# Renumbering of the neighbour codes in the sparse list builder, with the pad rows moved to the front of the gather table

A Trainium2 kernel in raw Bass, reviewed for correctness before it was run.

## The reference

~~~python
import numpy as np
import jax
import jax.numpy as jnp
def _softmax(x, axis=-1):
    return jax.nn.softmax(x, axis=axis)
def _gelu(x):
    return jax.nn.gelu(x, approximate=True)
def _silu(x):
    return jax.nn.silu(x)
def _sigmoid(x):
    return jax.nn.sigmoid(x)
def _layernorm(x, axis=-1, eps=1e-5):
    m = jnp.mean(x, axis=axis, keepdims=True)
    v = jnp.var(x, axis=axis, keepdims=True)
    return (x - m) / jnp.sqrt(v + eps)
def _scatter_add(tgt, idx, src, axis=0):
    return tgt.at[idx].add(src)
def _segment_sum(src, seg, n):
    return jax.ops.segment_sum(src, seg, n)
kernel_name = 'mk_adj_preln_d1_adj_256_b18c82'
def setup_inputs(seed: int = 0):
    np.random.seed(seed)
    _w = jnp.asarray
    def _rec_inputs():
        import jax
        import jax.numpy as jnp
        _gk = jax.random.key(seed)
        x = -0.000929 + 1 * jax.random.normal(jax.random.fold_in(_gk, 1), (8192, 256), jnp.float32)
        _w = (1.0 + jnp.arange(8192, dtype=jnp.float32)) ** -0.5
        _w = _w / _w.mean()
        _pij = jnp.clip(0.00195312 * _w[:, None] * _w[None, :], 0.0, 1.0)
        _a = jax.random.uniform(jax.random.fold_in(_gk, 2), (8192, 8192)) < _pij
        _a = jnp.logical_or(_a, jnp.eye(8192, dtype=bool))
        _af = _a.astype(jnp.float32)
        _af = _af * jax.random.uniform(jax.random.fold_in(_gk, 3), (8192, 8192), jnp.float32, 0.05, 1)
        adj = _af
        return x, adj
    x, adj = _rec_inputs()
    def _L0_gnn_setup():
        import jax, jax.numpy as jnp
        import numpy as np
        N = 4096
        IN = 256
        H = 8
        D = 32
        ALPHA = 0.2
        key = jax.random.key(seed)
        ks = jax.random.split(key, 9)
        xav = lambda k, sh: jax.random.normal(k, sh, jnp.float32) * np.float32(np.sqrt(2.0 / (sh[0] + sh[-1])))
        return {'x': jax.random.normal(ks[0], (N, IN), jnp.float32), 'adj_matrix': jax.random.uniform(ks[1], (N, N), jnp.float32), 'W': xav(ks[2], (H * D, IN)), 'We': xav(ks[3], (H, 1)), 'be': jnp.zeros((H,), jnp.float32), 'a_src': xav(ks[4], (H, D)), 'a_dst': xav(ks[5], (H, D)), 'Wr': xav(ks[6], (H * D, IN)), 'br': jnp.zeros((H * D,), jnp.float32)}
    _L0_gnn_all = _L0_gnn_setup()
    _L0_gnn_in = {k: v for k, v in _L0_gnn_all.items() if k in ('W', 'We', 'be', 'a_src', 'a_dst', 'Wr', 'br', )}
    del _L0_gnn_all
    return {
        "x": x,
        "adj": adj,
        "L0_gnn_W": _L0_gnn_in["W"],
        "L0_gnn_We": _L0_gnn_in["We"],
        "L0_gnn_be": _L0_gnn_in["be"],
        "L0_gnn_a_src": _L0_gnn_in["a_src"],
        "L0_gnn_a_dst": _L0_gnn_in["a_dst"],
        "L0_gnn_Wr": _L0_gnn_in["Wr"],
        "L0_gnn_br": _L0_gnn_in["br"],
    }
def reference(x, adj, L0_gnn_W, L0_gnn_We, L0_gnn_be, L0_gnn_a_src, L0_gnn_a_dst, L0_gnn_Wr, L0_gnn_br):
    import jax
    import jax.numpy as jnp
    def _L0_gnn_ref(x, adj_matrix, W, We, be, a_src, a_dst, Wr, br):
        import jax, jax.numpy as jnp
        import numpy as np
        N = 4096
        IN = 256
        H = 8
        D = 32
        ALPHA = 0.2
        n = x.shape[0]
        h = (x @ W.T).reshape(n, H, D)
        s_src = jnp.einsum('nhd,hd->nh', h, a_src)
        s_dst = jnp.einsum('nhd,hd->nh', h, a_dst)
        attn = s_src[:, None, :] + s_dst[None, :, :]
        attn = attn + adj_matrix[:, :, None] * We[:, 0] + be
        mask = (adj_matrix > 0)[:, :, None]
        attn = jnp.where(mask, attn, -jnp.inf)
        attn = jax.nn.leaky_relu(attn, ALPHA)
        attn = jax.nn.softmax(attn, axis=1)
        h_out = jnp.einsum('ijh,jhd->ihd', attn, h).reshape(n, H * D)
        return h_out + x @ Wr.T + br
    h = jnp.maximum(_layernorm(x, axis=-1), 0.0)
    x = x + _L0_gnn_ref(h, adj, L0_gnn_W, L0_gnn_We, L0_gnn_be, L0_gnn_a_src, L0_gnn_a_dst, L0_gnn_Wr, L0_gnn_br)
    return x
_drawn_inputs = setup_inputs
def setup_inputs(seed=0):
    import zlib
    import numpy as np
    out = dict(_drawn_inputs(seed))
    spreads = {'L0_gnn_be': (0.0, 2.0), 'L0_gnn_br': (0.0, 0.1)}
    factors = {'L0_gnn_We': 2.95, 'L0_gnn_a_src': 2.996}
    for name, (base, spread) in spreads.items():
        noise = np.random.default_rng([zlib.crc32(name.encode()), seed]).standard_normal(out[name].shape)
        drawn = base * np.exp(spread * noise) if base else spread * noise
        out[name] = jnp.asarray(drawn.astype(out[name].dtype))
    for name, factor in factors.items():
        out[name] = (out[name] * factor).astype(out[name].dtype)
    return out
~~~

## The kernel before

This version produced NaN or inf:

~~~text
NonfiniteError: work has 26 nan elements, 0.056423611111111105%
~~~

Parts that the change does not touch are left out, as marked.

~~~python
from contextlib import ExitStack
import numpy as np
import concourse.bass as bass
from concourse import mybir
ALU = mybir.AluOpType
ACT = mybir.ActivationFunctionType
F32 = mybir.dt.float32
U32 = mybir.dt.uint32
I32 = mybir.dt.int32
AX_X = mybir.AxisListType.X
P = 128
N = 8192
IN = 256
H = 8
D = 32
HD = H * D
TILES = N // P
UNITS = TILES // 2
ROW = HD + H
ALPHA = 0.2
EPS = 1e-5
NEG = -1e30
PAD = 8
JBITS = 17
LOW = (1 << JBITS) - 1
GSLOTS = 86
LANES = 4
PIECES = 8
PIECE = N // PIECES
FIRST = 1
HEAD = 10
CODE = N
GROUPS = ((4, (50, 32, 28, 24)),
          (8, (36, 26, 24, 22, 20, 18, 17, 15)),
          (16, (29, 20, 18, 16, 15, 14, 13, 11)),
          (24, (25, 17, 15, 14, 13, 12, 11, 9)),
          (32, (22, 15, 14, 13, 12, 11, 10, 8)),
          (40, (23, 15, 13, 12, 10, 9, 8, 7)),
          (48, (23, 13, 12, 11, 10, 9, 8, 7)),
          (56, (20, 13, 11, 10, 9, 8, 7, 6)))
DIRECT = (75, 61, 58)
SEGS = {1: (45, 2.2), 2: (30, 1.8), 3: (22, 1.8), 8: (18, 1.6), 14: (14, 1.8), 32: (9, 1.8)}
FOUND = (4, 7, 10, 12, 15, 16, 18, 20, 21, 22)
LEAD = 13
GMAX = max(len(ks) for _, ks in GROUPS)
KLIST = max(ks[0] for _, ks in GROUPS)
KMAX = 8 * (max(DIRECT) // 8 + 1)
VMAX = 8 * max(n for n, _ in SEGS.values())
WIDE = max(len(ks) * (HEAD + 2 * ks[0]) for _, ks in GROUPS)
RANKS = max(len(ks) * (ks[0] + 1) for _, ks in GROUPS)
OUTS = 4
LATE = 3
GROUP = 8
HALF = N // 2
class Source:
    def __init__(self, t, K, group, place):
        self.t, self.K, self.group, self.place = t, K, group, place
        self.segs, self.power = SEGS[max(a for a in SEGS if a <= t)]
        self.rounds = K // 8 + 1
class Unit:
    def __init__(self, u, K, source, group, place):
        self.u, self.K, self.source, self.group, self.place = u, K, source, group, place
        self.act_slots = K // 2 if K < 18 else 10 if K < 20 or K > 38 else 14 if K < 32 else 16
        self.parts = 2 if K < 30 else 3 if K < 40 else 8
    def dve_parts(self):
        n = self.K - self.act_slots
        cuts = [n * i // self.parts for i in range(self.parts + 1)]
        return list(zip(cuts[:-1], cuts[1:]))
    def slots(self, lo, hi):
        at, n = (self.ring + lo) % GSLOTS, hi - lo
        first = min(n, GSLOTS - at)
        return [(lo, at, first)] + ([(lo + first, 0, n - first)] if n > first else [])
    def slot(self, k):
        return self.slots(k, k + 1)[0][1]
class Group:
    def __init__(self, g, t0, ks):
        self.g, self.t0, self.ks, self.n, self.K = g, t0, ks, len(ks), ks[0]
        self.W, self.D = HEAD + 2 * ks[0], ks[0] + 1
        self.first = t0 - FIRST
        self.listed = t0 + self.n - FIRST
def plan():
    sources = [Source(FIRST + i, K, None, None) for i, K in enumerate(DIRECT)]
    units = [Unit(i, K, sources[i], None, None) for i, K in enumerate(DIRECT)]
    groups = []
    for g, (t0, ks) in enumerate(GROUPS):
        group = Group(g, t0, ks)
        groups.append(group)
        for i, K in enumerate(ks):
            sources.append(Source(t0 + i, group.K, group, i))
            units.append(Unit(len(units), K, None, group, i))
    found = [FOUND[u] if u < len(FOUND) else min(len(sources), u + LEAD) for u in range(len(units))]
    for group in groups:
        group.ranked_at = min(u for u in range(len(units)) if found[u] >= group.listed)
        group.dealt_after = min(max(group.ranked_at + 1, group.first - 3), group.first - 1)
        group.loaded_after = min(group.dealt_after + 1, group.first - 1)
    at, owner, part_sums, acts, issued = 0, [None] * GSLOTS, 0, 0, 0
    for un in units:
        un.ring = at
# ... lines 99 to 124 left out
def segments(n, power):
    bounds = [0]
    for s in range(1, n + 1):
        bounds.append(max(bounds[-1] + 8, int(round(N * (s / n) ** power))))
    return bounds
def gat_kernel(nc, x, adj, W, We, be, a_src, a_dst, Wr, br, out):
    table = nc.dram_tensor("table", (N + PAD, ROW), F32, kind="Internal").ap()
    resid = nc.dram_tensor("resid", (N, HD), F32, kind="Internal").ap()
    dst_rows = nc.dram_tensor("dst_rows", (H, N), F32, kind="Internal").ap()
    with ExitStack() as ctx:
        sources, units, groups, found = plan()
        lists = [nc.dram_tensor(f"lists{group.g}", (group.n * P, group.W), F32, kind="Internal").ap() for group in groups]
        def sb(name, shape, dt=F32):
            return ctx.enter_context(nc.sbuf_tensor(name, shape, dt))
        def sem(name):
            return ctx.enter_context(nc.semaphore(name))
        banks = ctx.enter_context(nc.psum_tensor("banks", [P, 8, 512], F32))
        ps_hnT = banks[:, 0:2, :].rearrange("p u (b n) -> p u b n", b=2)
        ps_hd = banks[:, 2:6, 0:ROW + H].rearrange("p (u b) n -> p u b n", u=2)
        ps_dst = banks[:, 2:6, 384:512].rearrange("p (u b) n -> p u b n", u=2)
        ps_res = banks[:, 6:8, :].rearrange("p u (b n) -> p u b n", b=2)
# ... lines 146 to 165 left out
        adj_sb = sb("adj_sb", [P, 2, N])
        arena = sb("arena", [P, GSLOTS * ROW + 4 * WIDE])
        gath = arena[:, 0:GSLOTS * ROW].rearrange("p (k r) -> p k r", r=ROW)
        stage, dealt = (arena[:, GSLOTS * ROW + i * 2 * WIDE:GSLOTS * ROW + (i + 1) * 2 * WIDE].rearrange(
            "p (b w) -> p b w", b=2) for i in range(2))
        work = sb("work", [P, max(5 * VMAX + 4 * KMAX, 2 * TILES * D)])
        val8, idx8, jpad, key_lo, key_hi = (work[:, i * VMAX:(i + 1) * VMAX] for i in range(5))
        idx8, jpad, key_lo, key_hi = (w.bitcast(U32) for w in (idx8, jpad, key_lo, key_hi))
        slot_lo, slot_hi = (work[:, 5 * VMAX + i * KMAX:5 * VMAX + (i + 1) * KMAX].bitcast(U32) for i in range(2))
        ahi = sb("ahi", [P, KMAX], U32)
        own = [sb(f"own{i}", [P, HEAD + 2 * K]) for i, K in enumerate(DIRECT)]
# ... lines 177 to 201 left out
        out_sb = w_flat[:, 0:OUTS * HD].rearrange("p (b n) -> p b n", n=HD)
        pad_row = prob[0:PAD, 0, 0:ROW]
        gflat = arena
        at = [0]
# ... lines 206 to 213 left out
        hnT = part(2 * 2 * IN).rearrange("p (u b n) -> p u b n", u=2, b=2)
        hd_sb = part(2 * 2 * (ROW + H)).rearrange("p (u b n) -> p u b n", u=2, b=2)
        rt_sb = part(2 * 2 * HD).rearrange("p (u b n) -> p u b n", u=2, b=2)
        dst_sb = part(2 * 2 * P).rearrange("p (u b n) -> p u b n", u=2, b=2)
# ... lines 218 to 220 left out
        sdev = part(4 * 2).rearrange("p (u b) -> p u b", u=4)
        assert at[0] <= GSLOTS * ROW
        bias_m = gflat[:, 0:N]
        dst_bc = gflat[:, N:2 * N]
# ... lines 225 to 238 left out
        S = {n: sem(n) for n in (
            "ones_set", "held", "ident_set", "blk_zero", "blk_in", "w_in", "small_in", "wt_done", "wt_copied",
            "x_in0", "x_in1", "x_in2", "x_in3", "x_free", "bn_done", "mv_done", "sd_done", "eps_set", "rstd_done", "hn_done", "hnT_ps", "hnT_done",
            "proj_done", "hd_copied", "dst_copied", "s_done", "res_done", "br_added",
            "hd_out0", "hd_out1", "res_out0", "res_out1", "dst_out0", "dst_out1", "pad_set", "pad_out", "base_set",
            "lower_set", "consts_set",
            "adj_in0", "adj_in1", "maxed", "scanned", "jshift", "masked_keys", "keyed", "sorted_",
            "dec", "decoded", "pre_done", "flag_a", "flag_b",
            "headed", "validated", "counted", "compared", "above_summed", "rank_ps", "rank_picked", "rank_added", "ranked",
            "over_a", "over_b", "over_c",
            "landed0", "landed1", "landed2", "landed3", "z1", "z2", "z3", "z_ready", "exped", "summed_p", "recip",
# ... lines 250 to 256 left out
        def flagged_tiles(eng, body):
            with eng.Fori(0, TILES // GROUP) as gr:
                some = eng.value_load(group_row[0:1, bass.ds(gr, 1)], min_val=0, max_val=1)
                with eng.If(some > 0):
                    with eng.Fori(0, GROUP) as r:
                        t = gr * GROUP + r
                        flag = eng.value_load(flag_row[0:1, bass.ds(t, 1)], min_val=0, max_val=1)
                        with eng.If(flag > 0):
                            body(eng, t)
# ... lines 266 to 269 left out
        def record(un):
            if un.group is None:
                return own[un.u][:, :]
            return dealt[:, un.group.g % 2, un.place * un.group.W:(un.place + 1) * un.group.W]
        def staged(so):
            if so.group is None:
                return own[so.t - FIRST][:, :]
            return stage[:, so.group.g % 2, so.place * so.group.W:(so.place + 1) * so.group.W]
        def pairs(rec, K):
            return rec[:, HEAD:HEAD + 2 * K].rearrange("p (k two) -> p k two", two=2)
        def listed(eng, un):
            if un.group is None:
                eng.wait_ge(S["decoded"], un.u + 1)
            else:
                landed(eng, un.group.load_seq + 1)
        load_adj = lambda t: adj[bass.ts(t, P), :]
        by_unit = lambda a, u: a[bass.ts(u, 2 * P), :].rearrange("(b p) n -> p b n", p=P)
        block = ctx.enter_context(nc.Block())
        @block.sync
        def _(sp):
            sp.dma_start(w_sb, W.rearrange("(q p) n -> p q n", p=P)).then_inc(S["w_in"], 16)
            sp.dma_start(wr_sb, Wr.rearrange("(q p) n -> p q n", p=P)).then_inc(S["w_in"], 16)
            sp.dma_start(br_all[:, :], br.partition_broadcast(P)).then_inc(S["small_in"], 16)
            sp.dma_start(be_all[:, :], be.partition_broadcast(P)).then_inc(S["small_in"], 16)
            sp.dma_start(we_all[:, :], We.rearrange("h a -> (h a)").partition_broadcast(P)).then_inc(S["small_in"], 16)
            sp.wait_ge(S["blk_zero"], 1)
            for q in range(2):
                for r in range(4):
                    h = 4 * q + r
                    for o, a in ((0, a_dst), (H, a_src)):
                        sp.dma_start(a_blk[D * r:D * r + D, q, o + h:o + h + 1],
                                     a[h, :].rearrange("(d a) -> d a", a=1)).then_inc(S["blk_in"], 16)
            with sp.Fori(0, UNITS // 4) as i:
                for q in range(4):
                    u = 4 * i + q
                    sp.wait_ge(S["x_free"], u + 1)
                    sp.dma_start(x_sb[:, q, :, :], by_unit(x, u)).then_inc(S[f"x_in{q}"], 16)
            for c, so in enumerate(sources):
                b = c % 2
                if c >= 2:
                    sp.wait_ge(S["scanned"], c - 1)
                for n in range(PIECES):
                    cols = slice(n * PIECE, (n + 1) * PIECE)
                    if n and so.t >= 16:
                        sp.wait_ge(S[f"adj_in{b}"], 16 * (c // 2 * PIECES + n))
                    sp.dma_start(adj_sb[:, b, cols], load_adj(so.t)[:, cols]).then_inc(S[f"adj_in{b}"], 16)
            sp.sem_inc(S["d_u1"], 2)
            done = sp.alloc_register("dense_sp")
            sp.reg_mov(done, 0)
            sp.wait_ge(S["gr_ready"], 1)
            def dense_tile(sp, t):
                    n = sp.snap(done)
                    sp.wait_ge(S["d_free"], n + 1)
                    sp.dma_start(a_t, load_adj(t)).then_inc(S["d_adj"], 16)
                    sp.dma_start(dres[:, :], resid[bass.ts(t, P), :]).then_inc(S["d_res"], 16)
                    with sp.Fori(0, H // 2) as hp:
                        for b in range(2):
                            g = n * H + hp * 2 + b
                            h = hp * 2 + b
                            for r in range(2):
                                sp.wait_ge(S["d_u1"], g * 2 + (r + 1))
                                sp.dma_start(dst_bc[:, r * HALF:(r + 1) * HALF],
                                             dst_rows[bass.ds(h, 1), r * HALF:(r + 1) * HALF].partition_broadcast(P)[:, 0, :]
                                             ).then_inc(S[f"d_dst{r}"], 16)
                            sp.wait_ge(S["d_pv"], g + 1)
                            sp.dma_start(h_sb[b][:, :].rearrange("p (c d) -> p c d", d=D),
                                         table[0:N, :].rearrange("(c p) r -> p c r", p=P)[:, :, bass.ts(h, D)]
                                         ).then_inc(S[f"d_h{b}"], 16)
                    sp.reg_add(done, done, 1)
            flagged_tiles(sp, dense_tile)
        @block.gpsimd
        def _(pool):
            pool.memset(ones[:, :], 1.0).then_inc(S["ones_set"], 1)
            pool.memset(eps[:, :], EPS).then_inc(S["eps_set"], 1)
            pool.memset(a_blk, 0.0).then_inc(S["blk_zero"], 1)
            pool.memset(flags[:, :], 1.0).then_inc(S["flag_init"], 1)
            for (n, power), base in seg_base.items():
                bounds = segments(n, power)
                for s in range(n):
                    last = pool.memset(base[:, 8 * s:8 * s + 8], float((bounds[s] + CODE) << JBITS))
            last.then_inc(S["base_set"], 1)
            pool.wait_ge(S["ones_set"], 1)
            pool.affine_select(out=ident[:, :], in_=ones[:, :], compare_op=ALU.is_equal, fill=0.0,
                               base=0, pattern=[[-1, P]], channel_multiplier=1).then_inc(S["ident_set"], 1)
            pool.affine_select(out=lower[:, :], in_=ones[:, :], compare_op=ALU.is_gt, fill=0.0,
                               base=0, pattern=[[1, P]], channel_multiplier=-1).then_inc(S["lower_set"], 1)
            pool.iota(ids[:, :], pattern=[[P, TILES]], base=0, channel_multiplier=1)
            pool.iota(numbers, pattern=[[1, KLIST + 1]], base=0, channel_multiplier=0,
                      allow_small_or_imprecise_dtypes=True)
            for group in groups:
                room = [P * sum(K > d for K in group.ks) for d in range(group.D)]
                edges = [d for d in range(group.D) if d == 0 or room[d] != room[d - 1]] + [group.D]
                for lo, hi in zip(edges[:-1], edges[1:]):
                    last = pool.memset(limits[:, group.g, lo:hi], float(room[lo]))
            last.then_inc(S["consts_set"], 1)
            pool.memset(pad_row[:, 0:HD], 0.0)
            pool.memset(pad_row[:, HD:ROW], NEG).then_inc(S["pad_set"], 1)
            pool.wait_ge(S["pad_set"], 1)
            pool.dma_start(table[N:N + PAD, :], pad_row).then_inc(S["pad_out"], 16)
            pool.wait_ge(S["small_in"], 48)
            with pool.Fori(0, UNITS // 2) as i:
                for q in range(2):
                    u = 2 * i + q
                    pool.wait_ge(S["hd_copied"], u + 1)
                    pool.dma_start(by_unit(table[0:N, :], u), hd_sb[:, q, :, 0:ROW]).then_inc(S[f"hd_out{q}"], 16)
                    pool.wait_ge(S["dst_copied"], u + 1)
                    pool.dma_start(dst_rows[:, bass.ts(u, 2 * P)].rearrange("h (b p) -> h b p", b=2),
                                   dst_sb[0:H, q, :, :]).then_inc(S[f"dst_out{q}"], 16)
                    pool.wait_ge(S["res_done"], u + 1)
                    nc.gpsimd.tensor_tensor(rt_sb[:, q, :, :], rt_sb[:, q, :, :],
                                            br_all[:, :].unsqueeze(1).to_broadcast([P, 2, HD]), ALU.add
                                            ).then_inc(S["br_added"], 1)
                    pool.wait_ge(S["br_added"], u + 1)
                    pool.dma_start(by_unit(resid, u), rt_sb[:, q, :, :]).then_inc(S[f"res_out{q}"], 16)
                    pool.dma_start(by_unit(out, u), rt_sb[:, q, :, :]).then_inc(S[f"res_out{q}"], 16)
            for b in range(2):
                for q, each in (("hd_out", 16), ("dst_out", 16), ("res_out", 32)):
                    pool.wait_ge(S[f"{q}{b}"], each * (UNITS // 2))
            pool.wait_ge(S["pad_out"], 16)
            def turn(seq):
                if seq >= LANES:
                    pool.wait_ge(S[f"landed{seq % LANES}"], 16 * (seq // LANES))
                return S[f"landed{seq % LANES}"]
            def gather(un):
                rec = pairs(record(un), un.K).bitcast(U32)
                listed(pool, un)
                waited = {"part_sum": 0, "tile_sum": 0}
                for k in range(un.K):
                    if un.free_at[k]:
                        summed, value = un.free_at[k]
                        if value > waited[summed]:
                            waited[summed] = value
                            pool.wait_ge(S[summed], value)
                    lane = turn(un.gather_seq + k)
                    pool.indirect_dma_start(
                        gath[:, un.slot(k), :], None, table[:, :],
                        bass.IndirectOffsetOnAxis(ap=rec[:, k, 0:1], axis=0),
                        bounds_check=N + PAD - 1, oob_is_err=False).then_inc(lane, 16)
            def store(un):
                pool.wait_ge(S["evac"], un.u + 1)
                lane = turn(un.store_seq)
                pool.indirect_dma_start(
                    out[:, :], bass.IndirectOffsetOnAxis(ap=record(un)[:, 0:1].bitcast(U32), axis=0),
                    out_sb[:, un.u % OUTS, :], None,
                    bounds_check=N - 1, oob_is_err=False, compute_op=ALU.add).then_inc(lane, 16)
            def deal(group):
                pool.wait_ge(S["ranked"], group.g + 1)
                for i in range(group.n):
                    lane = turn(group.deal_seq + i)
                    pool.indirect_dma_start(
                        lists[group.g][:, :], bass.IndirectOffsetOnAxis(ap=rank[:, group.g % 2, i:i + 1], axis=0),
                        stage[:, group.g % 2, i * group.W:(i + 1) * group.W], None,
                        bounds_check=group.n * P - 1, oob_is_err=False).then_inc(lane, 16)
            def load_dealt(group):
# ... lines 424 to 445 left out
        def _(dve):
# ... lines 447 to 473 left out
            def add_biases(u, q):
                dve.wait_ge(S["hd_copied"], u + 1)
                v.tensor_tensor(s_all[:, bass.ts(u, 2), :], hd_sb[:, q % 2, :, ROW:ROW + H],
                                be_all[:, :].unsqueeze(1).to_broadcast([P, 2, H]), ALU.add).then_inc(S["s_done"], 1)
                if not isinstance(u, int):
# ... lines 479 to 500 left out
            def find(c):
                so = sources[c]
                b, VN = c % 2, 8 * so.segs
                bounds = segments(so.segs, so.power)
                dve.wait_ge(S[f"adj_in{b}"], (c // 2 + 1) * 16 * PIECES)
                a = adj_sb[:, b, :]
                for s in range(so.segs):
                    last = v.max(val8[:, 8 * s:8 * s + 8], a[:, bounds[s]:bounds[s + 1]])
                last.then_inc(S["maxed"], 1)
                dve.wait_ge(S["maxed"], c + 1)
                for s in range(so.segs):
                    last = v.max_index(idx8[:, 8 * s:8 * s + 8], val8[:, 8 * s:8 * s + 8],
                                       a[:, bounds[s]:bounds[s + 1]])
                last.then_inc(S["scanned"], 1)
                v.tensor_reduce(flag8[:, :], val8[:, 0:VN].rearrange("p (s e) -> p s e", e=8)[:, :, 7],
                                AX_X, ALU.max).then_inc(S["flag_a"], 1)
                dve.wait_ge(S["scanned"], c + 1)
                v.scalar_tensor_tensor(out=jpad[:, 0:VN], in0=idx8[:, 0:VN], scalar=float(1 << JBITS),
                                       in1=seg_base[so.segs, so.power][:, :], op0=ALU.mult, op1=ALU.add
                                       ).then_inc(S["jshift"], 1)
                dve.wait_ge(S["jshift"], c + 1)
                v.scalar_tensor_tensor(out=jpad[:, 0:VN], in0=val8[:, 0:VN], scalar=0.0, in1=jpad[:, 0:VN],
                                       op0=ALU.is_gt, op1=ALU.mult).then_inc(S["masked_keys"], 1)
                dve.wait_ge(S["masked_keys"], c + 1)
                vb = val8[:, 0:VN].bitcast(U32)
                v.scalar_tensor_tensor(out=key_lo[:, 0:VN], in0=vb, scalar=LOW, in1=jpad[:, 0:VN],
                                       op0=ALU.bitwise_and, op1=ALU.bitwise_or)
                v.scalar_tensor_tensor(out=key_hi[:, 0:VN], in0=vb, scalar=JBITS, in1=jpad[:, 0:VN],
                                       op0=ALU.logical_shift_right, op1=ALU.bitwise_or).then_inc(S["keyed"], 1)
                dve.wait_ge(S["keyed"], c + 1)
            def sort_step(c, m):
                so = sources[c]
                VN, q = 8 * so.segs, m // 2
                kl, kh = key_lo[:, 0:VN].bitcast(F32), key_hi[:, 0:VN].bitcast(F32)
                sl, sh = slot_lo[:, 8 * q:8 * q + 8].bitcast(F32), slot_hi[:, 8 * q:8 * q + 8].bitcast(F32)
                if m:
                    dve.wait_ge(S["sorted_"], sorted_before[c] + m)
                if m % 2 == 0:
                    v.max(sl, kl)
                    v.max(sh, kh).then_inc(S["sorted_"], 1)
                elif q < so.rounds - 1:
                    v.match_replace(kl, sl, kl, 0.0)
                    v.match_replace(kh, sh, kh, 0.0).then_inc(S["sorted_"], 1)
                else:
                    v.tensor_scalar(ahi[:, 0:so.K], slot_hi[:, 0:so.K], JBITS, 0x7FFFFFFF, ALU.logical_shift_left,
                                    ALU.bitwise_and).then_inc(S["sorted_"], 1)
            def decode(c):
                so = sources[c]
                t, K, rec = so.t, so.K, staged(so)
                if so.group is not None and so.place == 0 and so.group.g >= 2:
                    before = groups[so.group.g - 2]
                    landed(dve, before.deal_seq + before.n)
                pv = pairs(rec, K).bitcast(U32)
                dve.wait_ge(S["sorted_"], sorted_before[c] + 2 * so.rounds)
                v.tensor_scalar(pv[:, :, 0], slot_lo[:, 0:K], JBITS, CODE, ALU.logical_shift_right, ALU.bitwise_xor)
                if so.group is None:
                    v.tensor_copy(rec[:, 0:1].bitcast(U32), ids[:, t:t + 1])
                    v.tensor_copy(rec[:, 2:HEAD], s_all[:, t, :])
                v.scalar_tensor_tensor(out=pv[:, :, 1], in0=slot_lo[:, 0:K], scalar=LOW, in1=ahi[:, 0:K],
                                       op0=ALU.bitwise_and, op1=ALU.bitwise_or).then_inc(S["decoded"], 1)
                dve.wait_ge(S["flag_a"], c + 1)
                v.tensor_tensor(flags[:, t:t + 1], flag8[:, :], slot_lo[:, K:K + 1].bitcast(F32), ALU.max
                                ).then_inc(S["flag_b"], 1)
            def count(group):
                g, n, K, D = group.g, group.n, group.K, group.D
                rec = stage[:, g % 2, 0:n * group.W].rearrange("p (n w) -> p n w", n=n)
                own_rows = slice(group.t0, group.t0 + n)
                va = valid[:, 0:n * K].rearrange("p (n k) -> p n k", n=n)
                sv, av = (w[:, 0:n * D].rearrange("p (n d) -> p n d", n=n) for w in (same, above))
                dg = degree[:, 0:n].unsqueeze(2).to_broadcast([P, n, D])
                dv = numbers[:, 0:D].unsqueeze(1).to_broadcast([P, n, D])
                v.tensor_copy(rec[:, :, 0].bitcast(U32), ids[:, own_rows])
                v.tensor_copy(rec[:, :, 2:HEAD], s_all[:, own_rows, :]).then_inc(S["headed"], 1)
                dve.wait_ge(S["decoded"], group.listed)
                places = rec[:, :, HEAD:].bitcast(U32).rearrange("p n (k two) -> p n k two", two=2)[:, :, :, 0]
                v.tensor_scalar(va, places, float(CODE), None, ALU.is_lt).then_inc(S["validated"], 1)
                dve.wait_ge(S["validated"], g + 1)
                v.tensor_reduce(degree[:, 0:n], va, AX_X, ALU.add).then_inc(S["counted"], 1)
                dve.wait_ge(S["counted"], g + 1)
                v.tensor_tensor(sv, dg, dv, ALU.is_equal)
                v.tensor_tensor(av, dg, dv, ALU.is_gt).then_inc(S["compared"], 1)
                dve.wait_ge(S["compared"], g + 1)
                v.tensor_reduce(above_sum[:, 0:D], above[:, 0:n * D].rearrange("p (n d) -> p d n", n=n), AX_X, ALU.add
                                ).then_inc(S["above_summed"], 1)
            def place(group):
                g, n, D = group.g, group.n, group.D
                own_rows = slice(group.t0, group.t0 + n)
                sv, av, pv = (w[:, 0:n * D].rearrange("p (n d) -> p n d", n=n) for w in (same, above, ps_rank))
                dve.wait_ge(S["rank_ps"], g + 1)
                v.tensor_tensor(av, sv, pv, ALU.mult).then_inc(S["rank_picked"], 1)
                v.tensor_tensor(excess[:, 0:D], ps_above[:, 0:D], limits[:, g, 0:D], ALU.subtract).then_inc(S["over_a"], 1)
                dve.wait_ge(S["rank_picked"], g + 1)
                v.tensor_reduce(rank_f[:, 0:n], av, AX_X, ALU.add).then_inc(S["rank_added"], 1)
                dve.wait_ge(S["over_a"], g + 1)
                v.tensor_reduce(over[:, :], excess[:, 0:D], AX_X, ALU.max).then_inc(S["over_b"], 1)
                dve.wait_ge(S["rank_added"], g + 1)
                v.tensor_copy(rank[:, g % 2, 0:n], rank_f[:, 0:n]).then_inc(S["ranked"], 1)
                dve.wait_ge(S["over_b"], g + 1)
                dve.wait_ge(S["flag_b"], group.listed)
                v.tensor_tensor(flags[:, own_rows], flags[:, own_rows], over[:, 0:1].to_broadcast([P, n]), ALU.max
                                ).then_inc(S["over_c"], 1)
            def softmax_step(un, m):
                u, K, b = un.u, un.K, un.u % 2
                z, pr = pre[:, b, 0:K * H], prob[:, b, 0:K * H]
                zv = z.rearrange("p (k h) -> p k h", h=H)
                zh, prh = (w.rearrange("p (k h) -> p h k", h=H) for w in (z, pr))
                if m == 0:
                    landed(dve, un.gather_seq + K)
                    dve.wait_ge(S["pre_done"], u + 1)
                    for k, at, n in un.slots(0, K):
                        last = v.tensor_tensor(zv[:, k:k + n, :], zv[:, k:k + n, :], gath[:, at:at + n, HD:ROW], ALU.add)
                    last.then_inc(S["z1"], 1)
                elif m == 1:
                    dve.wait_ge(S["z1"], u + 1)
                    v.scalar_tensor_tensor(out=z, in0=z, scalar=ALPHA, in1=z, op0=ALU.mult, op1=ALU.max
                                           ).then_inc(S["z2"], 1)
                elif m == 2:
                    dve.wait_ge(S["z2"], u + 1)
                    v.tensor_reduce(rmax[:, :], zh, AX_X, ALU.max).then_inc(S["z3"], 1)
                elif m == 3:
                    dve.wait_ge(S["z3"], u + 1)
                    v.tensor_tensor(zv, zv, rmax[:, :].unsqueeze(1).to_broadcast([P, K, H]), ALU.subtract
# ... lines 623 to 647 left out
            for un in units:
                while done_finds < found[un.u] - 1:
# ... lines 650 to 653 left out
                    done_finds += 1
                c = done_finds if done_finds < found[un.u] else None
                steps = 0 if c is None else 2 * sources[c].rounds
                if c is not None:
                    find(c)
                for m in range(max(steps, 7)):
# ... lines 660 to 662 left out
                weight(un)
                if c is not None:
                    decode(c)
                    done_finds += 1
# ... lines 667 to 675 left out
            dve.wait_ge(S["fl_row"], 1)
            v.tensor_scalar(flag_row[:, :], ps_flag_row[0:1, 0:TILES], 0.0, None, ALU.is_gt).then_inc(S["fl_ready"], 1)
            dve.wait_ge(S["fl_ready"], 1)
            v.tensor_reduce(group_row[:, :], flag_row[:, :].rearrange("p (g r) -> p g r", r=GROUP), AX_X, ALU.max
# ... lines 680 to 683 left out
            def dense_tile(dve, t):
# ... lines 685 to 688 left out
                    def scores(g, h, b):
# ... lines 690 to 693 left out
                        hold(dve, S["d_pv"], g + 1)
                        v.tensor_scalar(u[0], a_t[:, 0:HALF], we_all[:, bass.ds(h, 1)],
                                        s_all[:, bass.ds(t, 1), bass.ds(h, 1)].rearrange("p a h -> p (a h)"),
                                        ALU.mult, ALU.add).then_inc(S["d_own"], 1)
                        for r in range(2):
# ... lines 699 to 714 left out
                        dve.wait_ge(S["d_m2"], g + 1)
                        v.tensor_scalar(nmax[:, b:b + 1], uleak[:, b:b + 1], -1.0, None, ALU.mult
                                        ).then_inc(S["d_m"], 1)
                        leak(1)
                    def finish(g, h, b):
# ... lines 720 to 725 left out
                        dve.wait_ge(S["d_oT"], g + 1)
                        v.scalar_tensor_tensor(out=dout[:, bass.ts(h, D)], in0=ps_out[:, b, :],
                                               scalar=urec[:, b:b + 1], in1=dres[:, bass.ts(h, D)],
                                               op0=ALU.mult, op1=ALU.add).then_inc(S["d_fin"], 1)
                    hold(dve, S["d_res"], n * 16 + 16)
                    G = n * H
# ... lines 732 to 744 left out
        def _(act):
# ... lines 746 to 753 left out
            def copies(u, q):
                act.wait_ge(S["proj_done"], u + 1)
                if not isinstance(u, int) or u >= 2:
                    half = u // 2 if isinstance(u, int) else u >> 1
                    act.wait_ge(S[f"hd_out{q % 2}"], half * 16)
                    act.wait_ge(S[f"dst_out{q % 2}"], half * 16)
                    act.wait_ge(S["s_done"], u - 1)
                s.activation(hd_sb[:, q % 2, :, :], ps_hd[:, q % 2, :, :], ACT.Copy).then_inc(S["hd_copied"], 1)
                s.activation(dst_sb[0:H, q % 2, :, :], ps_dst[0:H, q % 2, :, :], ACT.Copy).then_inc(S["dst_copied"], 1)
            deviation(0, 0)
# ... lines 764 to 779 left out
            def prepare(un):
# ... lines 781 to 783 left out
                if un.u >= 2:
                    act.wait_ge(S["exped"], un.u - 1)
                pv = pre[:, b, 0:K * H].rearrange("p (k h) -> p h k", h=H)
                for h in range(H):
                    last = s.activation(pv[:, h, :], pairs(rec, K)[:, :, 1], ACT.Identity,
                                        scale=we_all[:, h:h + 1], bias=rec[:, 2 + h:3 + h])
                last.then_inc(S["pre_done"], 1)
# ... lines 791 to 810 left out
            def dense_tile(act, t):
                    n = act.snap(done)
                    def edge_scores(g, h, b):
                        hold(act, S["d_pv"], g + 1)
                        half = slice(HALF, N)
                        s.activation(u_sb[b][:, half], a_t[:, half], ACT.Identity, scale=we_all[:, bass.ds(h, 1)],
                                     bias=s_all[:, bass.ds(t, 1), bass.ds(h, 1)].rearrange("p a h -> p (a h)")
                                     ).then_inc(S["d_src"], 1)
                    def exponentials(g, b, r):
# ... lines 820 to 839 left out
                    G = n * H
# ... lines 841 to 848 left out
                    act.wait_ge(S["d_fin"], n * H + H)
                    act.dma_start(out[bass.ts(t, P), :], dout[:, :]).then_inc(S["d_out"], 16)
                    act.wait_ge(S["d_out"], n * 16 + 16)
                    act.sem_inc(S["d_free"], 1)
# ... lines 853 to 855 left out
        def _(pe):
# ... lines 857 to 878 left out
            def maps(u, q):
# ... lines 880 to 884 left out
                for b in range(2):
# ... lines 886 to 888 left out
                    for c in range(2):
                        rows = hnT[:, q, b, c * P:(c + 1) * P]
                        m.matmul(ps_dst[0:H, q, b, :], w_all[:, c, HD:ROW], rows, start=(c == 0), stop=(c == 1))
                    for c in range(2):
                        rows = hnT[:, q, b, c * P:(c + 1) * P]
# ... lines 894 to 991 left out
_INS = ["x", "adj", "L0_gnn_W", "L0_gnn_We", "L0_gnn_be", "L0_gnn_a_src", "L0_gnn_a_dst", "L0_gnn_Wr", "L0_gnn_br"]
_OUTS = [((N, HD), "float32")]
def kernel(**inputs):
# ... lines 995 to 1000 left out
    for name in _INS:
        a = _np.ascontiguousarray(inputs[name])
        arrays[f"in_{name}_dram"] = a
        args.append(nc.dram_tensor(f"in_{name}_dram", a.shape, _mybir.dt.from_np(a.dtype), kind="ExternalInput").ap())
    for i, (shape, dtype) in enumerate(_OUTS):
        dt = _mybir.dt.from_np(_np.dtype(dtype))
        args.append(nc.dram_tensor(f"out_{i}_dram", shape, dt, kind="ExternalOutput").ap())
# ... lines 1008 to 1012 left out
~~~

## The change

The kernel packs a neighbour's place and half of its edge weight into one 31-bit key, and sorts the keys as fp32 with max and match_replace. The change gives column j the code j + PAD and leaves code 0 for "no neighbour". The pad rows become rows 0 to 7 of `table` and node j becomes row j + PAD. A shift then turns a key directly into a gather row, and a place above zero marks a valid slot.

~~~diff
--- before.py
+++ after.py
@@ -28,9 +28,8 @@
 PIECES = 8
 PIECE = N // PIECES
 FIRST = 1
 HEAD = 10
-CODE = N
 GROUPS = ((4, (50, 32, 28, 24)),
           (8, (36, 26, 24, 22, 20, 18, 17, 15)),
           (16, (29, 20, 18, 16, 15, 14, 13, 11)),
           (24, (25, 17, 15, 14, 13, 12, 11, 9)),
@@ -332,9 +331,9 @@
                                              dst_rows[bass.ds(h, 1), r * HALF:(r + 1) * HALF].partition_broadcast(P)[:, 0, :]
                                              ).then_inc(S[f"d_dst{r}"], 16)
                             sp.wait_ge(S["d_pv"], g + 1)
                             sp.dma_start(h_sb[b][:, :].rearrange("p (c d) -> p c d", d=D),
-                                         table[0:N, :].rearrange("(c p) r -> p c r", p=P)[:, :, bass.ts(h, D)]
+                                         table[PAD:PAD + N, :].rearrange("(c p) r -> p c r", p=P)[:, :, bass.ts(h, D)]
                                          ).then_inc(S[f"d_h{b}"], 16)
                     sp.reg_add(done, done, 1)
             flagged_tiles(sp, dense_tile)
         @block.gpsimd
@@ -345,9 +344,9 @@
             pool.memset(flags[:, :], 1.0).then_inc(S["flag_init"], 1)
             for (n, power), base in seg_base.items():
                 bounds = segments(n, power)
                 for s in range(n):
-                    last = pool.memset(base[:, 8 * s:8 * s + 8], float((bounds[s] + CODE) << JBITS))
+                    last = pool.memset(base[:, 8 * s:8 * s + 8], float((bounds[s] + PAD) << JBITS))
             last.then_inc(S["base_set"], 1)
             pool.wait_ge(S["ones_set"], 1)
             pool.affine_select(out=ident[:, :], in_=ones[:, :], compare_op=ALU.is_equal, fill=0.0,
                                base=0, pattern=[[-1, P]], channel_multiplier=1).then_inc(S["ident_set"], 1)
@@ -364,15 +363,15 @@
             last.then_inc(S["consts_set"], 1)
             pool.memset(pad_row[:, 0:HD], 0.0)
             pool.memset(pad_row[:, HD:ROW], NEG).then_inc(S["pad_set"], 1)
             pool.wait_ge(S["pad_set"], 1)
-            pool.dma_start(table[N:N + PAD, :], pad_row).then_inc(S["pad_out"], 16)
+            pool.dma_start(table[0:PAD, :], pad_row).then_inc(S["pad_out"], 16)
             pool.wait_ge(S["small_in"], 48)
             with pool.Fori(0, UNITS // 2) as i:
                 for q in range(2):
                     u = 2 * i + q
                     pool.wait_ge(S["hd_copied"], u + 1)
-                    pool.dma_start(by_unit(table[0:N, :], u), hd_sb[:, q, :, 0:ROW]).then_inc(S[f"hd_out{q}"], 16)
+                    pool.dma_start(by_unit(table[PAD:PAD + N, :], u), hd_sb[:, q, :, 0:ROW]).then_inc(S[f"hd_out{q}"], 16)
                     pool.wait_ge(S["dst_copied"], u + 1)
                     pool.dma_start(dst_rows[:, bass.ts(u, 2 * P)].rearrange("h (b p) -> h b p", b=2),
                                    dst_sb[0:H, q, :, :]).then_inc(S[f"dst_out{q}"], 16)
                     pool.wait_ge(S["res_done"], u + 1)
@@ -551,9 +550,9 @@
                     before = groups[so.group.g - 2]
                     landed(dve, before.deal_seq + before.n)
                 pv = pairs(rec, K).bitcast(U32)
                 dve.wait_ge(S["sorted_"], sorted_before[c] + 2 * so.rounds)
-                v.tensor_scalar(pv[:, :, 0], slot_lo[:, 0:K], JBITS, CODE, ALU.logical_shift_right, ALU.bitwise_xor)
+                v.tensor_scalar(pv[:, :, 0], slot_lo[:, 0:K], JBITS, None, ALU.logical_shift_right)
                 if so.group is None:
                     v.tensor_copy(rec[:, 0:1].bitcast(U32), ids[:, t:t + 1])
                     v.tensor_copy(rec[:, 2:HEAD], s_all[:, t, :])
                 v.scalar_tensor_tensor(out=pv[:, :, 1], in0=slot_lo[:, 0:K], scalar=LOW, in1=ahi[:, 0:K],
@@ -572,9 +571,9 @@
                 v.tensor_copy(rec[:, :, 0].bitcast(U32), ids[:, own_rows])
                 v.tensor_copy(rec[:, :, 2:HEAD], s_all[:, own_rows, :]).then_inc(S["headed"], 1)
                 dve.wait_ge(S["decoded"], group.listed)
                 places = rec[:, :, HEAD:].bitcast(U32).rearrange("p n (k two) -> p n k two", two=2)[:, :, :, 0]
-                v.tensor_scalar(va, places, float(CODE), None, ALU.is_lt).then_inc(S["validated"], 1)
+                v.tensor_scalar(va, places, 0.0, None, ALU.is_gt).then_inc(S["validated"], 1)
                 dve.wait_ge(S["validated"], g + 1)
                 v.tensor_reduce(degree[:, 0:n], va, AX_X, ALU.add).then_inc(S["counted"], 1)
                 dve.wait_ge(S["counted"], g + 1)
                 v.tensor_tensor(sv, dg, dv, ALU.is_equal)
~~~

## The check

The check is the build for the chip, then a run in the instruction-level simulator with its race detector on. The run must end, and the outputs must be finite and agree with the reference within bounds. The ways it can end:

A. it passes
B. a data race: two accesses to the same memory (SBUF, PSUM or DRAM) that nothing orders, a PSUM bank conflict among them
C. a semaphore race: a wait that different increments can meet, or an increment or clear that is not ordered with a wait and can change what the wait sees
D. deadlock or hang: instructions wait on each other for ever, whether the build finds the cycle, the simulator stops, or the run times out
E. NaN or inf turns up in an output or on the way
F. wrong values: finite, but they differ from the reference by more than the check allows
G. a read of memory that was never written or still holds another tile's data, or an access out of bounds
H. the build refuses the kernel: no space, an operand or instruction that the hardware rules do not allow, or a check of the builder such as low-precision accumulation
I. the chip stops the program with an error

## The review, before the run

**The reported NaN.** The old code was `(bounds[s] + CODE) << JBITS` with CODE = 8192, so column j gave (8192 + j) << 17. For j ≥ 8128 the code is at least 16320 = 0x3FC0, the key is at least 0x7F800000, and the fp32 view is inf or NaN. The message fits. 26 elements at 0.0564 % means 46080 elements, or 128 × 360, which is `key_lo` or `key_hi` for the first source (45 segments × 8). The expected number of edges from rows 128–255 into the last 64 columns is also about 26.

**New range.** Codes run from 8 to 8199. The largest key is 8199 << 17 plus 17 low bits, about 0x400FFFFF, a float near 2.25. No key has an all-ones exponent.

**Exactness.** `idx8 * 131072 + seg_base` has at most 14 significant bits, so fp32 holds it and the conversion to uint32 is exact. The mask `is_gt 0.0` then `mult` yields the code or 0. The 17 weight bits stay below bit 17. `val >> 17` is under 2^14, so the OR never touches the code. `ahi` shifts the code out of the word.

**Sort agreement.** Codes are unique per row, so `key_lo` and `key_hi` sort in the same order. Empty entries are 0 and match_replace writes 0.0, so exhausted lists end in zeros.

**Doubtful place: subnormals.** Codes below 64 (j < 56) give keys below 0x00800000, which are subnormal fp32. The old bit 30 prevented that. These columns have the highest edge probability, so flushing would lose real neighbours. `max` and `match_replace` only compare and copy. The Trainium skill's page on DVE scalar operands and raw-bit mode describes fp32 ADD on raw patterns as exact through the subnormals, so the ALU does not appear to flush. Ordinary fp32 comparison in a simulator keeps them too.

The overflow flag `slot_lo[:, K:K+1]` can also be subnormal, and it later passes through an unseen cross-partition step before `> 0.0`. It is nonzero only if a row exceeds K. The K values look fitted to this graph. This place deserves the least trust.

**Decode.** `tensor_scalar(..., JBITS, None, ALU.logical_shift_right)` gives 0 or j + 8. The same None form is used elsewhere, for example for `nmax`. Dropping the xor is right because CODE is no longer added and the shifted key is already the gather row.

**Table.** All visible users moved together:
- The pad store goes to `table[0:PAD, :]`.
- The projection store goes through `by_unit(table[PAD:PAD + N, :], u)`.
- The dense read uses `table[PAD:PAD + N, :]`.

The two stores are disjoint (rows 0–7 and 8–8199). The highest gather index is 8199, equal to `bounds_check=N + PAD - 1`. The output scatter uses `ids`, which carry no offset.

**Pad semantics.** An empty slot has value 0 and place 0, and gathers zeros plus NEG. Leaky relu gives −2e29 and exp gives 0. The forced self loop keeps the row maximum above the pad value.

**Counting.** `places > 0.0` is true exactly for valid slots, as `< CODE` was, so degrees and ranks do not change.

**Ordering.** No semaphore or increment changes. Pool waits for `pad_out` ≥ 16 and for `hd_out0` and `hd_out1` before the first gather. `decoded` is still raised by the last decode instruction, behind the same `sorted_` wait. The key buffers' reuse is untouched.

**Leftover names.** CODE is removed. All four visible uses (definition, base memset, decode, count) are gone or replaced. A use in an omitted line would stop the build, but the omitted parts have little reason to need it.

**Space and shapes.** `table` keeps N + PAD rows and SBUF is unchanged.

The remaining risk is mostly in code after the first search, which the failing run never reached.

A 0.85, B 0.02, C 0.01, D 0.01, E 0.02, F 0.06, G 0.01, H 0.02, I 0.00

Forecast: A

## The result

The version read memory that it had not written, or went out of bounds.

~~~text
RuntimeError: Attempt to read data for sbuf tensor arena (id: 25) accessed memory that's partially uninitialized
~~~

## The repair

A later version passed the same check. Against the failing version:

~~~diff
--- before.py
+++ after.py
@@ -22,19 +22,19 @@
 NEG = -1e30
 PAD = 8
 JBITS = 17
 LOW = (1 << JBITS) - 1
 GSLOTS = 86
 LANES = 4
 PIECES = 8
 PIECE = N // PIECES
 FIRST = 1
-HEAD = 10
+HEAD = 9
 GROUPS = ((4, (50, 32, 28, 24)),
           (8, (36, 26, 24, 22, 20, 18, 17, 15)),
           (16, (29, 20, 18, 16, 15, 14, 13, 11)),
           (24, (25, 17, 15, 14, 13, 12, 11, 9)),
           (32, (22, 15, 14, 13, 12, 11, 10, 8)),
           (40, (23, 15, 13, 12, 10, 9, 8, 7)),
           (48, (23, 13, 12, 11, 10, 9, 8, 7)),
           (56, (20, 13, 11, 10, 9, 8, 7, 6)))
 DIRECT = (75, 61, 58)
@@ -548,34 +548,34 @@
                 t, K, rec = so.t, so.K, staged(so)
                 if so.group is not None and so.place == 0 and so.group.g >= 2:
                     before = groups[so.group.g - 2]
                     landed(dve, before.deal_seq + before.n)
                 pv = pairs(rec, K).bitcast(U32)
                 dve.wait_ge(S["sorted_"], sorted_before[c] + 2 * so.rounds)
                 v.tensor_scalar(pv[:, :, 0], slot_lo[:, 0:K], JBITS, None, ALU.logical_shift_right)
                 if so.group is None:
                     v.tensor_copy(rec[:, 0:1].bitcast(U32), ids[:, t:t + 1])
-                    v.tensor_copy(rec[:, 2:HEAD], s_all[:, t, :])
+                    v.tensor_copy(rec[:, 1:HEAD], s_all[:, t, :])
                 v.scalar_tensor_tensor(out=pv[:, :, 1], in0=slot_lo[:, 0:K], scalar=LOW, in1=ahi[:, 0:K],
                                        op0=ALU.bitwise_and, op1=ALU.bitwise_or).then_inc(S["decoded"], 1)
                 dve.wait_ge(S["flag_a"], c + 1)
                 v.tensor_tensor(flags[:, t:t + 1], flag8[:, :], slot_lo[:, K:K + 1].bitcast(F32), ALU.max
                                 ).then_inc(S["flag_b"], 1)
             def count(group):
                 g, n, K, D = group.g, group.n, group.K, group.D
                 rec = stage[:, g % 2, 0:n * group.W].rearrange("p (n w) -> p n w", n=n)
                 own_rows = slice(group.t0, group.t0 + n)
                 va = valid[:, 0:n * K].rearrange("p (n k) -> p n k", n=n)
                 sv, av = (w[:, 0:n * D].rearrange("p (n d) -> p n d", n=n) for w in (same, above))
                 dg = degree[:, 0:n].unsqueeze(2).to_broadcast([P, n, D])
                 dv = numbers[:, 0:D].unsqueeze(1).to_broadcast([P, n, D])
                 v.tensor_copy(rec[:, :, 0].bitcast(U32), ids[:, own_rows])
-                v.tensor_copy(rec[:, :, 2:HEAD], s_all[:, own_rows, :]).then_inc(S["headed"], 1)
+                v.tensor_copy(rec[:, :, 1:HEAD], s_all[:, own_rows, :]).then_inc(S["headed"], 1)
                 dve.wait_ge(S["decoded"], group.listed)
                 places = rec[:, :, HEAD:].bitcast(U32).rearrange("p n (k two) -> p n k two", two=2)[:, :, :, 0]
                 v.tensor_scalar(va, places, 0.0, None, ALU.is_gt).then_inc(S["validated"], 1)
                 dve.wait_ge(S["validated"], g + 1)
                 v.tensor_reduce(degree[:, 0:n], va, AX_X, ALU.add).then_inc(S["counted"], 1)
                 dve.wait_ge(S["counted"], g + 1)
                 v.tensor_tensor(sv, dg, dv, ALU.is_equal)
                 v.tensor_tensor(av, dg, dv, ALU.is_gt).then_inc(S["compared"], 1)
                 dve.wait_ge(S["compared"], g + 1)
@@ -779,19 +779,19 @@
             def prepare(un):
                 K, b = un.K, un.u % 2
                 rec = record(un)
                 listed(act, un)
                 if un.u >= 2:
                     act.wait_ge(S["exped"], un.u - 1)
                 pv = pre[:, b, 0:K * H].rearrange("p (k h) -> p h k", h=H)
                 for h in range(H):
                     last = s.activation(pv[:, h, :], pairs(rec, K)[:, :, 1], ACT.Identity,
-                                        scale=we_all[:, h:h + 1], bias=rec[:, 2 + h:3 + h])
+                                        scale=we_all[:, h:h + 1], bias=rec[:, 1 + h:2 + h])
                 last.then_inc(S["pre_done"], 1)
             def exps(un):
                 u, K, b = un.u, un.K, un.u % 2
                 act.wait_ge(S["z_ready"], u + 1)
                 if u >= 2:
                     act.wait_ge(S["act_weighted"], units[u - 1].act_before)
                 s.activation(prob[:, b, 0:K * H], pre[:, b, 0:K * H], ACT.Exp).then_inc(S["exped"], 1)
                 act.wait_ge(S["exped"], u + 1)
                 for k in range(K - un.act_slots, K):
~~~

## Which parts matter

Each of these was run through the same check:

- only the part of the repair at lines 31 to 31 (from `HEAD = 10`) of the failing version: was refused by the build ("AssertionError: tensor_copy free size mismatch: AP[0] has 7 elements per partition, AP[1] has 8 elements per partition /   line 1007, in kernel: gat_kernel(nc, *args) /   line 444, in gat_kernel: @block.vector")
- only the part of the repair at lines 557 to 557 (from `v.tensor_copy(rec[:, 2:HEAD], s_all[:, t, :])`) of the failing version: was refused by the build ("AssertionError: tensor_copy free size mismatch: AP[0] has 9 elements per partition, AP[1] has 8 elements per partition /   line 1007, in kernel: gat_kernel(nc, *args) /   line 444, in gat_kernel: @block.vector")
- only the part of the repair at lines 572 to 572 (from `v.tensor_copy(rec[:, :, 2:HEAD], s_all[:, own_rows, :]).then_inc(S["he`) of the failing version: was refused by the build ("AssertionError: tensor_copy free size mismatch: AP[0] has 36 elements per partition, AP[1] has 32 elements per partition /   line 1007, in kernel: gat_kernel(nc, *args) /   line 444, in gat_kernel: @block.vector")
- only the part of the repair at lines 788 to 788 (from `scale=we_all[:, h:h + 1], bias=rec[:, 2 + h:3 + h])`) of the failing version: read memory that it had not written, or went out of bounds ("RuntimeError: Attempt to read data for sbuf tensor own0 (id: 28) accessed memory that's uninitialized")
- the repair without its part at lines 31 to 31 (from `HEAD = 10`) of the failing version: was refused by the build ("AssertionError: tensor_copy free size mismatch: AP[0] has 9 elements per partition, AP[1] has 8 elements per partition /   line 1007, in kernel: gat_kernel(nc, *args) /   line 444, in gat_kernel: @block.vector")
- the repair without its part at lines 557 to 557 (from `v.tensor_copy(rec[:, 2:HEAD], s_all[:, t, :])`) of the failing version: was refused by the build ("AssertionError: tensor_copy free size mismatch: AP[0] has 7 elements per partition, AP[1] has 8 elements per partition /   line 1007, in kernel: gat_kernel(nc, *args) /   line 444, in gat_kernel: @block.vector")

## Why

**The fault.** Each list record has one column that no printed line writes, and `deal` copies the grouped records whole.

With `HEAD = 10` a record is `HEAD + 2 * ks[0]` columns wide. Its columns are filled as follows:
- `count` writes column 0 with `v.tensor_copy(rec[:, :, 0].bitcast(U32), ids[:, own_rows])`.
- `count` writes columns 2 to 9 with `v.tensor_copy(rec[:, :, 2:HEAD], s_all[:, own_rows, :])`, which is H = 8 values.
- `decode` writes the places and weights from column 10 on, through `pairs`.

That is 1 + 8 + 2K columns out of 10 + 2K. Column 1 is left over.

For grouped sources the record lies in `stage`, a slice of `arena` that starts at `GSLOTS * ROW`. The printed `assert at[0] <= GSLOTS * ROW` keeps the buffers cut by `part` below that point, so those do not cover the gap.

`deal` then waits for `ranked` and sends `stage[:, group.g % 2, i * group.W:(i + 1) * group.W]` to the `lists` tensor. In group 0, K is 50, so the slice is 110 columns, of which 109 are written. That fits the message about `arena` being "partially uninitialized". The wait order is sound: every write that exists is done before the DMA. One write does not exist.

**Why it shows now.** The change leaves the record's layout, the columns that are written and the copy in `deal` as they were. The version before stopped on NaN in `work`; the count in the message fits the first source's keys, which `find` builds and `sort_step` reads as fp32. No list can be dealt before those keys are sorted. The change moved the codes out of the inf/NaN range, and the run got as far as the older fault. The repair leaves the changed lines as they are and passes, so the new codes, the moved pad rows and the dropped xor are not the cause.

**The repair.** `HEAD = 9` removes the spare column, and the scores move to columns 1 to 8. The record then has 1 + 8 + 2K written columns out of 9 + 2K. This cures the fault: no column is left to read unwritten.

The edits form one layout change:
- `HEAD = 9` alone is refused with 7 elements against 8.
- Either `tensor_copy` edit alone is refused, with 9 against 8 or 36 against 32.
- The repair without the `HEAD` part, or without the direct copy, is refused for the same kind of mismatch.

The bias edit alone builds, and then reads `own0` where it is uninitialized. With `HEAD = 10` its first bias is column 1. This fits column 1 of `own0`, a direct record, not having been written when `prepare` read it. In the failing version the direct records do no harm, because their readers in the printed lines take columns selectively.

The bias edit is still needed for correct values. With `HEAD = 9` and the old `rec[:, 2 + h:3 + h]`, head 7 would take column 9, the first place code (not run).

Filling column 1 of `stage` before `deal`, with the layout kept, should also satisfy the check (not run).

**Not settled.** The message does not name the reading instruction. `deal` is the only printed read of `arena` that spans column 1, but some lines are left out.

## On a chip

By the printed code it would probably do no harm on a chip: the stale word in column 1 would travel to `lists` and back into `dealt`, and no printed reader uses it. `prepare` takes columns 2 to 9, `store` column 0 and `gather` the pairs; this rests on the code alone, with some lines left out, and no chip run is shown.

## The review in hindsight

The review gave G a chance of 0.01. It checked the bounds of the gather table and that the table is stored before the first gather. Its sentence "`table` keeps N + PAD rows and SBUF is unchanged" is right about space, but nothing in the review asks whether the list records in SBUF are fully written. The review itself noted that the code after the first search was "which the failing run never reached", yet it did not check the records that code copies for unwritten columns. Its checks followed the changed lines and the values that depend on them.

The evidence was in printed lines: `HEAD = 10`, the write to column 0, the write to `2:HEAD`, the pairs from `HEAD`, and the full-width source slice in `deal`. Adding the written columns gives 9 + 2K against a width of 10 + 2K.

The explanation of the earlier NaN fits its message. The place it doubted, subnormal keys and an overflow flag that can be subnormal, caused no failure in this check: the repaired version keeps both and passes.

## What to carry to other kernels

When a change cures an early stop, the stopped run shows nothing about the code behind the stop, so review it as if it were new, unchanged lines included. For a packed record that is copied whole, add up the columns that each writer fills, counting overlaps once, and compare the sum with the record's width. A padding column that no later step uses still counts as a read when a DMA moves the whole record. A change to the header width has to move every writer and every reader of the shifted fields together.
